# A change to a kernel

A Trainium2 kernel in raw Bass. Each change is traced through the code before it is run; then its result is given, and at the end why.

## The inputs

From the reference program:

~~~python
kernel_name = 'mk_decoder_preln_d4_seqx_r8_a0a6e4'
~~~

The reference program's inputs, by name, type and shape:

~~~text
x: float32 [16, 128, 128]
ctx_1024: float32 [16, 128, 128]
fside_SxS2_0: float32 [128, 128]
L0_attn_W_attn: float32 [128, 384]
L0_attn_W_proj: float32 [128, 128]
L0_xattn_ifgate_w: float32 [16, 384]
L0_xattn_ifgate_b: float32 [16]
L0_xattn_outnorm_w: float32 [128]
L0_ffn_w_gate: float32 [128, 8]
L0_ffn_w_noise: float32 [128, 8]
L0_ffn_Wd: float32 [8, 128, 64]
L0_ffn_bd: float32 [8, 64]
L0_ffn_Wu: float32 [8, 64, 128]
L0_ffn_bu: float32 [8, 128]
L1_attn_rotation_params: float32 [16, 8]
L1_attn_entangle_params: float32 [16, 8]
L1_xattn_ln_g: float32 [128]
L1_xattn_ln_b: float32 [128]
L1_xattn_cln_g: float32 [128]
L1_xattn_cln_b: float32 [128]
L1_xattn_Wq: float32 [128, 1024]
L1_xattn_Wkv: float32 [128, 128]
L1_xattn_Wo: float32 [1024, 128]
L1_xattn_Wff1: float32 [128, 1024]
L1_xattn_Wff2: float32 [512, 128]
L1_ffn_W1: float32 [512, 128]
L1_ffn_b1: float32 [512]
L1_ffn_W2: float32 [128, 512]
L1_ffn_b2: float32 [128]
L1_ffn_scale: float32 []
L2_attn_W_in: float32 [128, 512]
L2_attn_conv_w: float32 [256, 1, 4]
L2_attn_conv_b: float32 [256]
L2_attn_W_x: float32 [256, 96]
L2_attn_W_dt: float32 [64, 256]
L2_attn_b_dt: float32 [256]
L2_attn_A_log: float32 [256, 16]
L2_attn_D_param: float32 [256]
L2_attn_W_out: float32 [256, 128]
L2_xattn_W_q: float32 [128, 1024]
L2_xattn_W_k: float32 [128, 1024]
L2_xattn_W_v: float32 [128, 1024]
L2_xattn_W_out: float32 [1024, 128]
L2_xattn_b_out: float32 [128]
L2_ffn_w_gate: float32 [352, 128]
L2_ffn_w_up: float32 [352, 128]
L2_ffn_w_down: float32 [128, 352]
L3_attn_Wq: float32 [128, 512]
L3_attn_bq: float32 [512]
L3_attn_Wk: float32 [128, 512]
L3_attn_bk: float32 [512]
L3_attn_Wv: float32 [128, 512]
L3_attn_bv: float32 [512]
L3_attn_Wo: float32 [512, 128]
L3_attn_bo: float32 [128]
L3_attn_alpha: float32 [8, 64]
L3_attn_aug_param: float32 [1, 8, 64]
L3_attn_ln_scale: float32 [128]
L3_attn_ln_bias: float32 [128]
L3_xattn_w: float32 [1, 1, 128]
L3_xattn_u: float32 [1, 1, 128]
L3_ffn_gate_w: float32 [14, 128]
L3_ffn_w1: float32 [14, 128, 256]
L3_ffn_b1: float32 [14, 256]
L3_ffn_w2: float32 [14, 256, 128]
L3_ffn_b2: float32 [14, 128]
~~~

## The kernel

This version passes the check below. Parts that the changes do not touch are left out, as marked.

~~~python
from contextlib import ExitStack
import numpy as np
import concourse.bass as bass
from concourse import mybir
from concourse.alu_op_type import AluOpType as ALU
F32 = mybir.dt.float32
BF16 = mybir.dt.bfloat16
U32 = mybir.dt.uint32
I32 = mybir.dt.int32
ACT = mybir.ActivationFunctionType
AX = mybir.AxisListType
P = 128
NB = 16
D = 128
QUAD = 4
NQ = NB // QUAD
TOK = NB * P
QT = QUAD * P
# ... lines 19 to 71 left out
        self.nc, self.G, self.tag, self.stack, self.sems = nc, G, tag, ExitStack(), []
# ... lines 73 to 106 left out
def row_stats(nc, s, src, eps, twice=False):
    HALF = NB // 2
# ... lines 109 to 123 left out
        both, apart, spread, apart2 = (small[:, n, bs] for n in range(4))
# ... lines 125 to 151 left out
def variances(nc, dve, own, done, G, bs, eps, twice, link=None):
    st, both, apart, spread = (G.st[:, bs], *(G.spread[:, n, bs] for n in range(3)))
# ... lines 154 to 162 left out
    nc.vector.tensor_scalar(G.rs[:, bs], apart, 1.0 / D, eps, ALU.mult, ALU.add).then_inc(done, 1)
def scales(nc, pool, own, done, G, bs, eps, twice):
    rs, rs2, var, neg_half = G.rs[:, bs], G.rs2[:, bs], G.var[:, bs], G.neg_half[:, bs]
    power = nc.gpsimd.tensor_tensor(rs, rs, neg_half, ALU.pow)
    if not twice:
        power.then_inc(done, 1)
# ... lines 169 to 175 left out
    nc.gpsimd.tensor_tensor(rs, rs, rs2, ALU.mult).then_inc(done, 1)
def normal(ops, G, b):
    return ops.tensor_scalar(G.xn[:, b, :], G.x[:, b, :], G.mean[:, b:b + 1], G.rs[:, b:b + 1], ALU.subtract, ALU.mult)
def keep_clock(nc, G, bank, n):
    for _ in range(n):
        nc.tensor.matmul(G.ps[:, bank, :], G.ident_bf[:], G.mask_kq_bf[:].unsqueeze(1).broadcast_to([P, 4, P]), start=True, stop=True)
class Ahead:
    def __init__(self, nc, G, s, first=NB - QUAD, twice=False, eps=1e-5):
        self.nc, self.G, self.first, self.twice, self.eps = nc, G, first, twice, eps
# ... lines 185 to 187 left out
        G.begun = self
# ... lines 189 to 193 left out
    def scales(self, pool):
        pool.wait_ge(self.ready, 1)
        scales(self.nc, pool, self.own_pool, self.scaled, self.G, slice(0, self.first), self.eps, self.twice)
# ... lines 197 to 210 left out
class Rest:
    def __init__(self, nc, G, s, begun):
        self.nc, self.G, self.first, self.applied, self.twice, self.eps = nc, G, begun.first, begun.applied, begun.twice, begun.eps
# ... lines 214 to 216 left out
    def variances(self, dve):
        variances(self.nc, dve, self.own, self.ready, self.G, self.bs, self.eps, self.twice)
    def scales(self, pool):
        pool.wait_ge(self.ready, 1)
        scales(self.nc, pool, self.own_pool, self.scaled, self.G, self.bs, self.eps, self.twice)
    def share(self, b, me):
        return (b % QUAD == QUAD - 1) == bool(me)
    def early(self, eng, ops, me, q=None):
        for b in range(self.applied, self.first):
            if self.share(b, me) and q in (None, b // QUAD):
                normal(ops, self.G, b).then_inc(self.normed[me], 1)
    def late(self, eng, ops, me, q=None):
        eng.wait_ge(self.scaled, 1)
        for b in range(self.first, NB):
            if self.share(b, me) and q in (None, b // QUAD):
                normal(ops, self.G, b).then_inc(self.normed[me], 1)
    def wait_normed(self, pe, q):
        for me in range(2):
            after(pe, self.normed[me], sum(self.share(b, me) for b in range(self.applied, QUAD * (q + 1))))
class Lead:
    def __init__(self, nc, G, s, weights, banks, gT=None, bT=None):
        self.nc, self.G, self.weights, self.banks, self.gT, self.bT = nc, G, weights, banks, gT, bT
        self.spent, G.spent = G.spent, []
        for handle in G.cleared:
            nc.release_semaphore(handle)
        G.cleared = []
        begun, G.begun = G.begun, None
# ... lines 244 to 251 left out
        nc, G = self.nc, self.G
# ... lines 253 to 258 left out
    def scalar(self, act, q):
        nc, G = self.nc, self.G
        act.wait_ge(self.turned, q + 1)
        dst, bank = G.xnT[:, q * QUAD:(q + 1) * QUAD, :], heads4(G.ps[:, self.banks[q], :])
        if self.gT is None:
            nc.scalar.copy(dst, bank).then_inc(self.stored, 1)
        else:
            nc.scalar.activation(dst, bank, ACT.Identity, bias=self.bT, scale=self.gT).then_inc(self.stored, 1)
# ... lines 267 to 273 stand in the diff
        src, begun, G.begun = (lambda b: G.x[:, b, :]), G.begun, None
    first, G.started = not G.started, True
    spent, G.spent = G.spent, []
    for handle in G.cleared:
        nc.release_semaphore(handle)
    G.cleared = []
    with Scope(nc, G, f"ln_{tag}") as s:
        if begun is None:
            mean, rs, rstd, stats_of, rstd_of = row_stats(nc, s, src, eps, twice)
# ... lines 283 to 287 left out
        def _(sp):
            if first:
                load_rest(nc, G, sp)
            if fetch:
                for group in EARLY:
                    sp.wait_ge(G.loaded[group], 16)
                sp.dma_start(G.pack[fetch], G.aps[fetch]).then_inc(G.loaded[fetch], 16)
            clear_spent(nc, G, sp, spent)
            for group in (weights, *more) if weights else ():
                sp.wait_ge(G.loaded[group], 16)
        @block.vector
        def _(dve):
# ... lines 300 to 318 left out
            if also:
                dve.wait_ge(G.loaded[weights], 16)
                also(dve)
        @block.gpsimd
        def _(pool):
# ... lines 324 to 332 left out
            if also_pool:
                also_pool(pool)
        @block.tensor
        def _(pe):
            if first:
# ... lines 338 to 344 stand in the diff
                    rest.wait_normed(pe, q)
# ... lines 346 to 365 left out
def wide_attention(nc, G, cfg, gT=None, bT=None):
    U, DV, HALF = 2, 64, 4
    STEPS = NB * U
# ... lines 369 to 372 left out
    with Scope(nc, G, cfg.tag) as s:
# ... lines 374 to 386 left out
        (b_made, b_set, x_ready, p_made, q_set, k_set, v_set, scored, bias_added, maxed, exped, inverted, normed, turned,
         copied, summed, o_copied, out_made, added) = (s.sem(n) for n in (
             "b_made", "b_set", "x_ready", "p_made", "q_set", "k_set", "v_set", "scored", "bias_added", "maxed", "exped",
# ... lines 390 to 392 left out
        engine = {name: eng for name, _, _, _, eng in cfg.proj}
# ... lines 394 to 399 left out
        def due(D, late):
            found = [(name, D // U + ahead_of) for name, parity, late_, ahead_of, _ in cfg.proj if (parity, late_) == (D % U, late)]
            return [(name, b) for name, b in found if b < NB] if D < STEPS else []
        def finished(D):
            b = (D - 4) // U
            return b if D >= 4 and D % U == 0 and b < NB else None
        order = [(name, 0) for name in first]
        for D in range(STEPS + 3):
# ... lines 408 to 429 left out
        def _(pe):
# ... lines 431 to 448 left out
            def scores(D):
                b, u = D // U, D % U
                pe.wait_ge(q_set, U * b + u + 1)
                pe.wait_ge(k_set, U * b + u + 1 if own else b + 1)
# ... lines 453 to 469 left out
            def times_v(D):
                b, u = D // U, D % U
                pe.wait_ge(copied, 2 * D + 2)
                pe.wait_ge(v_set, U * b + u + 1 if own else b + 1)
# ... lines 474 to 486 left out
            def finish(b):
                pe.wait_ge(o_copied, U * (b + 1))
# ... lines 489 to 547 left out
        def _(act):
# ... lines 549 to 553 left out
            def exponentials(D, n):
# ... lines 555 to 561 left out
                ins.then_inc(exped, 1)
# ... lines 563 to 591 left out
        def _(dve):
            def maximum(D, n):
# ... lines 594 to 597 left out
                if cfg.bias:
                    values = biased[:, D % 2, n, :]
                    nc.vector.tensor_tensor(values, S_of(D, n), cfg.bias(D % U, n), ALU.add).then_inc(bias_added, 1)
# ... lines 601 to 606 left out
            def invert(D, n):
                dve.wait_ge(exped, 2 * D + n + 1)
                after(dve, normed, 2 * (D - 2) + n + 1)
                nc.vector.reciprocal(recip[:, D % 2, n, :], row_sum[:, D % 2, n, :]).then_inc(inverted, 1)
            def add(b):
                dve.wait_ge(out_made, b + 1)
                if cfg.b_out is not None and b % QUAD == 0:
                    dve.wait_ge(x_ready, b // QUAD + 1)
                nc.vector.tensor_tensor(G.x[:, b, :], G.x[:, b, :], ring("out", b)[:, 0:P], ALU.add).then_inc(added, 1)
                if ahead:
                    dve.wait_ge(added, b + 1)
                    ahead.stats(b)
# ... lines 619 to 679 left out
def narrow_attention(nc, G, tag, w=None, q_scale=None, prepare=None):
    H, DH, U, VP = 16, 8, 2, 32
    SCALE = DH ** -0.5
    STEPS = NB * U
    projected = w is not None
# ... lines 685 to 688 left out
    first, G.started = not G.started, True
    with Scope(nc, G, tag) as s:
# ... lines 691 to 713 left out
        Q, K, V, E = (slice(n * P, (n + 1) * P) for n in range(4))
        block = s.block()
        at = lambda t: (t // U, t % U)
        s_bank = lambda t: 2 * (t % 2)
# ... lines 718 to 728 left out
        def _(pe):
# ... lines 730 to 752 left out
            def turn(t):
                if projected:
                    pe.wait_ge(evened, t + 1)
                else:
                    pe.wait_ge(exped, t + 1)
# ... lines 758 to 783 left out
            def finish(b):
# ... lines 785 to 790 left out
                else:
                    pe.wait_ge(o_copied, U * (b + 1))
# ... lines 793 to 797 left out
            if projected:
                for _ in range(6):
                    nc.tensor.matmul(G.ps[:, O_BANK, 0:P], G.c["ident"], G.c["decay"], start=True, stop=True)
            lead.needs(pe)
            lead.tensor(pe, 0)
            if projected:
                project(0)
                pe.wait_ge(consts, 1)
                keep_clock(nc, G, O_BANK, 4)
            else:
                lead.tensor(pe, 1)
                keep_clock(nc, G, X_BANK, 10)
            for t in range(STEPS + OUT_LAG + 1):
                b, s_ = at(t)
                if t < STEPS:
                    scores(t)
                if not projected and t < OUT_LAG:
                    keep_clock(nc, G, X_BANK, 5)
# ... lines 816 to 819 left out
                if not projected and t < 2:
                    lead.tensor(pe, 2 + t)
# ... lines 822 to 827 stand in the diff
                        lead.wait(pe, NB - 1)
                    times_v(t - V_LAG)
                v = t - OUT_LAG
                if 0 <= v < STEPS and v % U == U - 1:
                    finish(v // U)
        @block.scalar
        def _(act):
            def take(b):
# ... lines 836 to 838 left out
                after(act, scored, U * (b - 1))
# ... lines 840 to 842 left out
                after(act, summed, U * (b - 3))
                heads = G.ps[:, X_BANK, V].rearrange("p (i j d) -> p j i d", i=4, j=4)
                nc.scalar.copy(v_heads[:, b % 4], heads).then_inc(p_taken, 1)
            def take_o(t):
                b, s_ = at(t)
                if projected:
                    if s_ == U - 1:
# ... lines 850 to 862 left out
            for t in range(STEPS + V_LAG + 1):
                b, s_ = at(t)
                if t < STEPS:
# ... lines 866 to 873 left out
                    ins.then_inc(exped, 1)
# ... lines 875 to 880 left out
                if V_LAG <= t < STEPS + V_LAG:
                    take_o(t - V_LAG)
        @block.vector
        def _(dve):
            def sums(t):
                dve.wait_ge(exped, t + 1)
# ... lines 887 to 900 left out
            def add(b):
                dve.wait_ge(out_made, b + 1)
                nc.vector.tensor_tensor(G.x[:, b, :], G.x[:, b, :], G.ps[:, X_BANK, E], ALU.add).then_inc(added, 1)
# ... lines 904 to 912 left out
            if prepare:
                lead.needs(dve)
                prepare(dve)
# ... lines 916 to 932 left out
            for t in range(STEPS + OUT_LAG + 1):
                b, s_ = at(t)
                if t < STEPS:
                    dve.wait_ge(scored, t + 1)
                    after(dve, exped, t - 1)
                    nc.vector.tensor_reduce(neg_max[:, t % 2, :], by_head(S_of(t), 8), AX.X, ALU.max, negate=True).then_inc(maxed, 1)
                if projected and 1 <= t < STEPS + 1:
                    sums(t - 1)
                if projected and t < 2:
                    lead.rest.late(dve, nc.vector, 0, t + 1 + t)
# ... lines 943 to 949 stand in the diff
                    dve.wait_ge(turned, v + 1)
                    after(dve, summed, v - 1)
                    if projected:
                        nc.vector.tensor_tensor(probsT[:, v % 2, :, :], by_head(T_all, 8),
                                                G.c["decay"].unsqueeze(1).broadcast_to([P, 8, P]), ALU.mult).then_inc(copied, 1)
                    else:
                        nc.vector.tensor_copy(probsT[:, v % 2, :, :], by_head(T_all, 8)).then_inc(copied, 1)
                v = t - OUT_LAG
# ... lines 958 to 963 stand in the diff
            def keys(b):
# ... lines 965 to 967 left out
                else:
                    lead.wait(pool, b)
                    source = G.xnT[:, b, :]
                after(pool, scored, U * (b - 1))
# ... lines 972 to 975 left out
                if not projected:
                    after(pool, summed, U * (b - 3))
# ... lines 978 to 985 left out
            for t in range(STEPS + OUT_LAG + 1):
                b, s_ = at(t)
                if projected and 0 < t <= STEPS:
# ... lines 989 to 996 left out
                if t == (STEPS if projected else DONE):
# ... lines 998 to 1004 left out
def l1_attn(nc, G):
    w = G.w["l1_attn"]
    with Scope(nc, G, "l1_attn_in") as s:
        q_scale = s.sb("q_scale", [P, 1])
        own = s.sem("own")
        def prepare(dve):
            nc.vector.scalar_tensor_tensor(q_scale[:], w["rot"], 8 ** -0.5, w["ent"], ALU.mult, ALU.mult).then_inc(own, 1)
            dve.wait_ge(own, 1)
        narrow_attention(nc, G, "l1_attn", q_scale=q_scale[:], prepare=prepare)
class Wkv:
    SCANS, PIECES = 4, 8
    def __init__(self, nc, G, s):
        self.nc, self.G, self.w = nc, G, G.w["l3_rwkv"]
# ... lines 1018 to 1031 left out
    def scalar(self, act, t):
        nc, G = self.nc, self.G
        if t == 0:
            act.wait_ge(G.loaded["ctxT"], 16)
# ... lines 1036 to 1039 left out
        quad = slice(t // 4 * QUAD, (t // 4 + 1) * QUAD)
        if t % 4 == 1:
            nc.scalar.activation(self.ek[:, quad, 1:1 + P], G.ctxT[:, quad, :], ACT.Exp).then_inc(self.ek_set, 1)
        else:
            nc.scalar.activation(self.cur[:, quad, :], G.ctxT[:, quad, :], ACT.Exp, bias=self.w["u"]).then_inc(self.cur_set, 1)
    def decay(self, pool):
        nc, keep = self.nc, self.keep
        for rows in (self.ek, self.ekv):
            nc.gpsimd.memset(rows[:, :, 0:1], 0.0)
            nc.gpsimd.memset(rows[:, :, 1 + P:2 + P], 0.0)
        link = Link(pool, self.zeroed)
        link(nc.gpsimd.memset(keep[:], 0.0))
        link(nc.gpsimd.memset(keep[:, :, 1:1 + P], 1.0))
        pool.wait_ge(self.ew_set, 1)
        flat = keep[:].rearrange("p b t -> p (b t)")
        nc.gpsimd.tensor_scalar(flat, flat, self.ew[:, 0:1], None, ALU.mult)
    def gpsimd(self, pool, t, wait_keys):
        nc, G = self.nc, self.G
        if t == 0:
            self.decay(pool)
        if t % 2 == 0 and 2 <= t <= 4 * NQ:
# ... lines 1061 to 1066 left out
            else:
                pool.wait_ge(self.cur_set, q + 1)
                nc.gpsimd.tensor_tensor(self.cur_v[:, quad, :], self.cur[:, quad, :], G.ctxT[:, quad, :], ALU.mult).then_inc(self.own_set, 1)
# ... lines 1070 to 1101 left out
        quad = slice(q * QUAD, (q + 1) * QUAD)
# ... lines 1103 to 1105 left out
        quad = slice(q * QUAD, (q + 1) * QUAD)
# ... lines 1107 to 1117 left out
def l1_xattn(nc, G):
# ... lines 1119 to 1127 left out
    LAST = NQ - 1
# ... lines 1129 to 1165 left out
            def add(q):
                dve.wait_ge(out_made, q + 1)
                x = G.x[:, q * QUAD:(q + 1) * QUAD, :]
                nc.vector.tensor_tensor(x, x, heads4(G.ps[:, OUT[q % 2], :]), ALU.add).then_inc(added, 1)
                dve.wait_ge(added, q + 1)
# ... lines 1171 to 1207 left out
        self.nc, self.G, self.w = nc, G, G.w["l2_mamba"]
# ... lines 1209 to 1220 left out
        nc, G = self.nc, self.G
# ... lines 1222 to 1224 left out
        nc, G, TAPS = self.nc, self.G, self.TAPS
# ... lines 1226 to 1231 left out
        nc, G = self.nc, self.G
# ... lines 1233 to 1236 left out
        nc, G, w, NS = self.nc, self.G, self.w, self.NS
# ... lines 1238 to 1253 left out
        nc, G = self.nc, self.G
# ... lines 1255 to 1266 left out
def l1_ffn(nc, G, kept):
# ... lines 1268 to 1270 left out
    with Scope(nc, G, "l1_ffn") as s:
# ... lines 1272 to 1315 left out
        def _(pe):
            def prepare(q):
# ... lines 1318 to 1407 left out
            def add(q):
                dve.wait_ge(out_made, q + 1)
                dve.wait_ge(biased, q + 1)
                x = G.x[:, q * QUAD:(q + 1) * QUAD, :]
                nc.vector.tensor_tensor(x, x, heads4(G.ps[:, OUT[q % 2], :]), ALU.add).then_inc(added, 1)
# ... lines 1413 to 1459 left out
def l2_xattn(nc, G):
    w = G.w["l2_xattn"]
    with Scope(nc, G, "l2_xattn_in") as s:
        bias = s.sb("bias", [P, 16, P])
        own = s.sem("own")
        def prepare(dve, u):
# ... lines 1466 to 1474 left out
def top_two(nc, dve, own, G, logits, top8, work, gates, n, nb=NB, link=None):
# ... lines 1476 to 1480 left out
    same, rank, more, keep = (work[:, j, :, :] for j in range(4))
# ... lines 1482 to 1496 left out
def l0_mlstm_and_moe(nc, G):
    wm = G.w["l0_moe"]
    E, CH = 8, 4
    w = G.w["l0_mlstm"]
    H, DH, CAP, EPS = 8, 16, 15.0, 5e-5
# ... lines 1502 to 1504 left out
    with Scope(nc, G, "l0_mlstm") as s:
# ... lines 1506 to 1520 left out
        decay = s.sb("decay", [P, 2, H, P])
# ... lines 1522 to 1527 left out
        (prepared, gates_made, gates_set, logs_set, own, own_pool, rows_set, floor_set, cols_turned,
         cols_set, spread, high_set, high_taken, split_set, q_ready, e_made, s_made, exped, multiplied, summed, o_copied,
         o_turned, o_read, squared, ms_set, rrms_set, evened, added, half_set) = (s.sem(n) for n in (
             "prepared", "gates_made", "gates_set", "logs_set", "own", "own_pool", "rows_set",
             "floor_set", "cols_turned", "cols_set", "spread", "high_set", "high_taken", "split_set", "q_ready",
             "e_made", "s_made", "exped", "multiplied", "summed", "o_copied", "o_turned", "o_read", "squared", "ms_set", "rrms_set",
# ... lines 1534 to 1548 left out
        (n_ready, n_scaled, n_normed, n_turned, n_stored, rated, less_set, less_exped, picked_set, gates_turned, gates_stored,
         m_blank, split3, made, relued, m_multiplied, out_made, m_added, c_normed, c_turned, c_stored) = (s.sem(n) for n in (
             "n_ready", "n_scaled", "n_normed", "n_turned", "n_stored", "rated", "less_set", "less_exped", "picked_set", "gates_turned",
             "gates_stored", "m_blank", "split3", "made", "relued", "m_multiplied", "out_made", "m_added", "c_normed", "c_turned",
             "c_stored"))
        context = G.ctx1.rearrange("p b (h d) -> p b h d", h=8)[:, :, :, 0:DH]
        def prepare(dve):
# ... lines 1556 to 1559 left out
            wg = w["wg"].rearrange("p (a g h) -> p a g h", a=3, g=2)
            fourfold = lambda a: a.unsqueeze(2).broadcast_to([P, 2, 4, H])
            steps = lambda a: a.rearrange("p g (k c) -> p g k c", c=40)[:, :, :, 0:H]
            nc.vector.tensor_copy(steps(wq[:]), fourfold(wg[:, 0, :, :]))
            nc.vector.tensor_tensor(steps(wkv[:]), fourfold(wg[:, 1, :, :]), fourfold(wg[:, 2, :, :]), ALU.add)
# ... lines 1565 to 1568 left out
        def prepare_split(dve):
# ... lines 1570 to 1574 left out
                nc.vector.memset(rows[R3:P, :], 0.0)
            nc.vector.tensor_copy(thrice[:], G.c["ident"].rearrange("p (q k) -> p q k", q=NQ).unsqueeze(2)
# ... lines 1577 to 1588 stand in the diff
        def _(pe):
            for gate in (1, 0):
                for k in range(4):
                    for weights_of, tokens in ((wq, G.xnT), (wkv, G.ctxT)):
                        for j in range(4):
                            mm = nc.tensor.matmul(G.ps[32 * j:32 * j + 32, G_BANK[gate], 0:P], weights_of[:, gate, 32 * k:32 * k + 32], tokens[:, 4 * j + k, :],
                                                  start=k == 0 and weights_of is wq, stop=k == 3 and weights_of is wkv, skip_group_check=True)
                mm.then_inc(gates_made, 1)
# ... lines 1597 to 1602 stand in the diff
                                          q_pair[rows, b, :, :], start=True, stop=True)
                if b == NB - 2:
# ... lines 1605 to 1614 stand in the diff
                    nc.tensor.matmul(G.ps[:, R_BANK, :], G.ident_bf[:], G.mask_kq_bf[:].unsqueeze(1).broadcast_to([P, 4, P]),
                                     start=True, stop=True)
            score(0)
            pe.wait_ge(gates_set, 1)
            keep_clock(6)
# ... lines 1620 to 1629 left out
            for part in range(2):
                for n in range(2):
                    keep_clock(2)
# ... lines 1633 to 1635 left out
            keep_clock(4)
            pe.wait_ge(floor_set, 1)
            nc.tensor.transpose(G.ps[:, 6, 0:P], floor_row[:], G.c["ident"]).then_inc(cols_turned, 1)
            def exponents(b):
                if b == 0:
                    pe.wait_ge(split_set, 2)
                after(pe, exped, b)
# ... lines 1643 to 1674 left out
            def turn_tokens(q):
                pe.wait_ge(n_normed, QUAD * (q + 1))
                pe.wait_ge(gates_stored, q)
                for j in range(QUAD):
                    mm = nc.tensor.transpose(G.ps[:, N_BANK, j * P:(j + 1) * P], G.xn[:, q * QUAD + j, :], G.c["ident"])
# ... lines 1680 to 1686 stand in the diff
            def turn_gates(q):
                pe.wait_ge(picked_set, q + 1)
# ... lines 1689 to 1694 left out
            def make(q, c):
                pe.wait_ge(n_stored, q + 1)
                pe.wait_ge(gates_stored, q + 1)
                if (q, c) == (0, 0):
                    pe.wait_ge(exped, NB)
# ... lines 1700 to 1702 left out
                nc.tensor.matmul(G.ps[:, bank, :], wm["wd"][:, c * P:(c + 1) * P], G.xnT[:, quad(q), :], start=True, stop=True)
                nc.tensor.matmul(G.ps[:, bank + 1, :], spread3[:, c * P:(c + 1) * P], gatesT3[:, q % 2, :], start=True, stop=True)\
                  .then_inc(made, 1)
            def give(q):
                pe.wait_ge(m_multiplied, CH * (q + 1))
                after(pe, m_added, q)
                for j in range(QUAD):
                    tok = slice(j * P, (j + 1) * P)
                    for c in range(CH):
                        nc.tensor.matmul(G.ps[:, Y_BANK, tok], gated[:, q % 2, c, tok], wm["wu"][:, c * P:(c + 1) * P],
# ... lines 1713 to 1723 left out
            for b in range(NB):
                exponents(b)
# ... lines 1726 to 1731 stand in the diff
            turn_gates(0)
            for q in range(NQ):
# ... lines 1734 to 1742 left out
                if q + 1 < NQ:
                    rate(q + 1)
# ... lines 1745 to 1749 left out
        def _(act):
# ... lines 1751 to 1778 left out
            def take_tokens(q):
                act.wait_ge(n_turned, q)
                nc.scalar.copy(G.xnT[:, quad(q), :], heads4(G.ps[:, N_BANK, :])).then_inc(n_stored, 1)
            for b in range(NB):
                act.wait_ge(e_made, b + 1)
                after(act, multiplied, b - 1)
                nc.scalar.activation(decay[:, b % 2, :, :].rearrange("p (k h) t -> p k (h t)", k=2), G.ps[:, 0:2, :],
                                     ACT.Exp).then_inc(exped, 1)
# ... lines 1787 to 1790 left out
            def exponentials(q):
                act.wait_ge(less_set, q + 1)
# ... lines 1793 to 1798 left out
            def relu(q, c):
                act.wait_ge(made, CH * q + c + 1)
                after(act, m_multiplied, CH * q + c - 1)
                nc.scalar.activation(hidden[:, c % 2, :], G.ps[:, M_BANK[c % 2], :], ACT.Relu, bias=wm["bd"][:, c:c + 1])\
                  .then_inc(relued, 1)
            def store_context(q):
                act.wait_ge(c_turned, q + 1)
                nc.scalar.activation(G.wkv[:, quad(q), :], heads4(G.ps[:, C_BANK, :]), ACT.Identity,
                                     bias=G.w["l1_xattn"]["cln_b"], scale=G.w["l1_xattn"]["cln_g"]).then_inc(c_stored, 1)
# ... lines 1808 to 1826 left out
        def _(dve):
# ... lines 1828 to 1869 left out
            def spreads(q):
                link.catch()
                variances(nc, dve, own, n_ready, G, quad(q), 1e-5, False, link)
            def normals(q):
                dve.wait_ge(n_scaled, q + 1)
# ... lines 1875 to 1884 stand in the diff
            def share(q):
                dve.wait_ge(less_exped, q + 1)
                link(nc.vector.tensor_tensor(gates[:], gates[:], weight[:], ALU.mult))
                link(nc.vector.tensor_reduce(total[:], gates[:], AX.X, ALU.add))
                link(nc.vector.reciprocal(total[:], total[:]))
                link(nc.vector.tensor_scalar(total[:], total[:], 0.5, None, ALU.mult))
                link(nc.vector.tensor_tensor(gates[:], gates[:], along(total[:], [P, QUAD, E]), ALU.mult))
                after(dve, gates_turned, q)
                for n in range(2):
                    link(nc.vector.tensor_copy(gates3[:, :, n, :], gates[:]))
                    link(nc.vector.tensor_tensor(gates[:], gates[:], gates3[:, :, n, :], ALU.subtract))
                nc.vector.tensor_copy(gates3[:, :, 2, :], gates[:]).then_inc(picked_set, 1)
# ... lines 1897 to 1901 left out
            def add(q):
                dve.wait_ge(out_made, q + 1)
                nc.vector.tensor_tensor(G.x[:, quad(q), :], G.x[:, quad(q), :], heads4(G.ps[:, Y_BANK, :]), ALU.add).then_inc(m_added, 1)
                dve.wait_ge(m_added, q + 1)
# ... lines 1906 to 1917 stand in the diff
                dve.wait_ge(s_made, b + 1)
                after(dve, summed, b - 1)
# ... lines 1920 to 1934 stand in the diff
            normals(1)
# ... lines 1936 to 1942 left out
            choose(1)
            close(PAIRS - 4)
            share(1)
            close(PAIRS - 3)
            spreads(2)
# ... lines 1948 to 1954 left out
            choose(2)
            close(PAIRS - 2)
            share(2)
            close(PAIRS - 1)
            spreads(3)
# ... lines 1960 to 1965 left out
            choose(3)
            for b in range(NB)[quad(0)]:
                ahead.stats(b)
            share(3)
# ... lines 1970 to 1984 left out
        def _(pool):
            nc.gpsimd.memset(minus_half[:], -0.5).then_inc(half_set, 1)
            for q in range(NQ):
# ... lines 1988 to 1992 left out
                nc.gpsimd.tensor_tensor(q_pair[:, quad(q), :, :], G.xnT[:, quad(q), :].unsqueeze(2).broadcast_to([P, QUAD, 2, P]),
# ... lines 1994 to 1998 left out
            link(nc.gpsimd.tensor_copy(bu_rest[:], full(G, "l0_moe", "bu")))
# ... lines 2000 to 2020 left out
def l2_mamba(nc, G, kept):
# ... lines 2022 to 2026 left out
    LAST = NQ * NS - 1
# ... lines 2028 to 2033 left out
    with Scope(nc, G, "l2_mamba") as s:
# ... lines 2035 to 2070 left out
        def _(pe):
# ... lines 2072 to 2081 left out
            def z_branch(q, half):
# ... lines 2083 to 2086 left out
                nc.tensor.matmul(G.ps[:, X_BANK[half], :], w["w_in"][:, (2 + half) * P:(3 + half) * P],
                                 G.xnT[:, q * QUAD:(q + 1) * QUAD, :], start=True, stop=True).then_inc(z_made, 1)
# ... lines 2089 to 2094 left out
            def x_step(q):
                for half in range(2):
                    mm = nc.tensor.matmul(G.ps[:, XD_BANK, :], w["w_x"][:, half * P:(half + 1) * P], xc[:, half, :, :],
                                          start=half == 0, stop=half == 1)
                mm.then_inc(xd_made, 1)
# ... lines 2100 to 2145 left out
            keep_clock(nc, G, 5, 5)
# ... lines 2147 to 2151 left out
            keep_clock(nc, G, 4, 6)
            x_bc(0, 1)
            x_bc(0, 0)
            x_step(0)
# ... lines 2156 to 2160 left out
            spread_c(0)
            for t in range(LAST + 1):
# ... lines 2163 to 2168 stand in the diff
                    add_state(t - 2, 0)
                if n >= 3 or (n == 0 and q > 0):
# ... lines 2171 to 2186 left out
                if q + 1 < NQ:
# ... lines 2188 to 2190 left out
                        convolve(q + 1, *order[first + 1])
                    if n == 10:
# ... lines 2193 to 2199 stand in the diff
                    if n == 13:
                        take_high(q + 1, 1)
# ... lines 2202 to 2204 left out
            keep_clock(nc, G, BC_BANK, 3)
            project_out(NQ - 1, 0)
            project_out(NQ - 1, 1)
            keep_clock(nc, G, BC_BANK, 6)
        @block.scalar
        def _(act):
# ... lines 2211 to 2232 left out
            def take_xd(q):
                act.wait_ge(xd_made, q + 1)
                after(act, dt_made, 2 * q)
                after(act, out_made, 2 * (q - 1))
                nc.scalar.copy(xd, G.ps[:, XD_BANK, :]).then_inc(xd_copied, 1)
# ... lines 2238 to 2241 left out
            def decay(t, half):
                q, n = at(t)
                act.wait_ge(tanh_set, 2 * q + half + 1)
                after(act, (h0_set, h1_set)[half], t)
                nc.scalar.activation(bank4(DA_BANK[half])[:, :, 1:], th[:, q % 2, half, :, 1:], ACT.Exp,
                                     scale=a_scale[:, half, n:n + 1], bias=a_bias[:, half, n:n + 1]).then_inc((dA0_set, dA1_set)[half], 1)
            def copy_b(t):
                if both_on_dve(t):
                    return
                act.wait_ge(b_made, t + 1)
                after(act, dBx1_pool, pool_fed(t) - 1)
                nc.scalar.copy(b_sb[:, pool_fed(t) % 2, :, :], bank4(B_BANK)).then_inc(b_copied, 1)
# ... lines 2254 to 2263 left out
            take_xd(0)
# ... lines 2265 to 2268 left out
            copy_b(0)
            act.wait_ge(zeroed, 1)
            decay(0, 0)
# ... lines 2272 to 2287 stand in the diff
                if n == 2:
                    branch_z(q, 1)
                    branch_z(q, 0)
                if q + 1 < NQ:
                    if n in (6, 9):
# ... lines 2293 to 2300 stand in the diff
        def _(dve):
            def step_size(q, half):
# ... lines 2303 to 2330 left out
            def scan(t, half):
                if half == 0:
                    dve.wait_ge(dBx0_set, t + 1)
                elif both_on_dve(t):
# ... lines 2335 to 2350 left out
            def add(q):
                dve.wait_ge(out_made, 2 * (q + 1))
                x = G.x[:, q * QUAD:(q + 1) * QUAD, :]
                nc.vector.tensor_tensor(x, x, bank4(OUT_BANK), ALU.add).then_inc(added, 1)
# ... lines 2355 to 2426 left out
def fp4(nc, link, src, out, work, small, done):
# ... lines 2428 to 2440 left out
    v.tensor_tensor(out, blocks(scaled), along(scale, [P, n, FP4]), ALU.mult).then_inc(done, 1)
def l2_ffn_and_l3(nc, G):
    wf, w, we = G.w["l2_ffn"], G.w["l3_attn"], G.w["l3_moe"]
    I, IC = 352, [(0, 128), (128, 128), (256, 96)]
    H, DH, CH = 8, 64, 4
    E, EC = 14, 2
    LAST = NQ - 1
    with Scope(nc, G, "l23") as s:
# ... lines 2449 to 2459 left out
        x_step = h_step[:, 0:QT]
        xqT = s.sb("xqT", [P, QT])
        decay = s.sb("decay", [P, CH])
# ... lines 2463 to 2482 left out
        both, apart, spread, mean, ve, rs = (small[:, n, :] for n in range(6))
# ... lines 2484 to 2501 left out
        nothing = s.sb("nothing", [P, D])
# ... lines 2503 to 2537 left out
        G.stored = True
# ... lines 2539 to 2555 left out
        quad = lambda q: slice(q * QUAD, (q + 1) * QUAD)
# ... lines 2557 to 2560 left out
        def _(sp):
            def load_rows(q):
                sp.wait_ge(scattered, 16 * 2 * QUAD * (q + 1))
                after(sp, rows_up, GROUPS * (q - 1))
                if q == 0:
                    sp.wait_ge(s_made, NQ)
# ... lines 2567 to 2597 left out
        def _(pe):
# ... lines 2599 to 2697 left out
            def attend(q):
# ... lines 2699 to 2710 left out
                mm.then_inc(s_made, 1)
# ... lines 2712 to 2754 left out
            def rate(q):
                pe.wait_ge(m_copied, q + 1)
                after(pe, less_max, q)
                after(pe, biased, q - 1)
                if q == 0:
                    pe.wait_ge(G.loaded["l3_moe"], 16)
                for j in range(QUAD):
                    mm = nc.tensor.matmul(G.ps[:, B_BANK, j * E:(j + 1) * E], G.xnT[:, q * QUAD + j, :], we["gate"], start=True, stop=True)
                mm.then_inc(rated, 1)
# ... lines 2764 to 2869 left out
        def _(act):
# ... lines 2871 to 2885 left out
            def take_attended(q):
                act.wait_ge(t_turned, q + 1)
                nc.scalar.copy(G.xnT[:, quad(q), :], heads4(G.ps[:, N_BANK, :])).then_inc(t_copied, 1)
# ... lines 2889 to 2905 left out
            def attend(q):
# ... lines 2907 to 2910 left out
                act.wait_ge(s_made, q + 1)
# ... lines 2912 to 2916 left out
                nc.scalar.activation(probs[:], probs[:], ACT.Exp, scale=DH ** -0.5).then_inc(exped, 1)
# ... lines 2918 to 2939 left out
            def take_tokens(q):
                act.wait_ge(m_turned, q + 1)
                nc.scalar.copy(G.xnT[:, quad(q), :], heads4(G.ps[:, M_BANK, :])).then_inc(m_copied, 1)
# ... lines 2943 to 2950 left out
            def choose(q, m):
                if m == 0:
                    act.wait_ge(owners_set, q + 1)
                    act.reg_load(numbers, owners[0:1, q, :])
                after(act, y_made, PAIRS * (q - 1) + (FIXED + m) // 2 + 1)
                e = act.snap(numbers[m], min_val=0, max_val=E - 1)
                nc.scalar.copy(chosen[:, m, :], we["experts"][:, bass.ds(e * X, X)]).then_inc(chosen_set, 1)
# ... lines 2958 to 2966 left out
            nc.scalar.activation(decay[:], w["alpha"], ACT.Sigmoid).then_inc(dec_set, 1)
# ... lines 2968 to 3008 left out
        def _(dve):
# ... lines 3010 to 3034 left out
            def scale_up(out_, scaled, scale, done):
                nc.vector.tensor_tensor(out_, blocks(scaled), along(scale, [P, scale.shape[1], FP4]), ALU.mult).then_inc(done, 1)
# ... lines 3037 to 3091 left out
            def spreads(q, ready):
                for b in range(NB)[quad(q)]:
                    link.note(nc.vector.bn_stats(G.st[:, b, :, :].rearrange("p a c -> p (a c)"), G.x[:, b, :]))
                link.catch()
                variances(nc, dve, own, ready, G, quad(q), 1e-5, False, link)
# ... lines 3097 to 3111 left out
            def shares(q):
                dve.wait_ge(exped, q + 1)
# ... lines 3114 to 3131 left out
            def below_max(q):
                dve.wait_ge(rated, q + 1)
# ... lines 3134 to 3360 left out
        def _(pool):
# ... lines 3362 to 3421 left out
            def fetch(q):
# ... lines 3423 to 3511 left out
def load_rest(nc, G, sp):
    for group in LAYOUT:
        if group == "l0_mlstm":
            sp.dma_start(G.ctxT[:], G.aps["ctxT"]).then_inc(G.loaded["ctxT"], 16)
            sp.dma_start(G.ctx1, G.aps["ctx1"]).then_inc(G.loaded["ctx1"], 16)
# ... lines 3517 to 3541 left out
        G = State()
        def sb(name, shape, dt=F32):
            return stack.enter_context(nc.sbuf_tensor(name, shape, dt))
        G.x = sb("x", [P, NB, D])
        G.xn = sb("xn", [P, NB, D])
        G.xnT = sb("xnT", [P, NB, P])
        G.ctxT = sb("ctxT", [P, NB, P])
        G.ctx1_flat = sb("ctx1", [P, NB * 8 * 17 + 16])
        G.ctx1 = G.ctx1_flat[:, 0:NB * 8 * 17].rearrange("p (b k) -> p b k", b=NB)
        G.odd_at = G.ctx1_flat[:, 0:TOK]
        G.wkv = sb("wkv", [P, NB, P])
        G.wkv_rows = G.ctxT
        G.aps, G.out = aps, out
        G.st = sb("st", [P, NB, 2, 3])
        G.spread = sb("spread", [P, 3, NB])
        G.mean, G.rs, G.rs2, G.var, G.neg_half = (sb(name, [P, NB]) for name in ("mean", "rs", "rs2", "var", "neg_half"))
        G.ones = sb("ones", [P, 512])
        G.ident_bf = sb("ident_bf", [P, P], BF16)
        G.rows3_bf = sb("rows3_bf", [P, 32], BF16)
        G.mask_qk_bf = sb("mask_qk_bf", [P, P], BF16)
        G.mask_kq_bf = sb("mask_kq_bf", [P, P], BF16)
# ... lines 3563 to 3576 left out
        G.c = G.w["const"]
        G.c["ones_row"] = G.ones[0:1, 0:P]
        G.ps = stack.enter_context(nc.psum_tensor("ps", [P, 8, 512], F32))
# ... lines 3580 to 3586 left out
def constants():
# ... lines 3588 to 3592 left out
    decay = np.where(back >= 0, values[np.clip(back, 0, P - 1)], 0.0)
# ... lines 3594 to 3617 left out
def laid_out(a):
    wa = a["L0_attn_W_attn"]
    L = {"const": constants()}
    L["l0_attn"] = dict(wq=wa[:, :128], wk=wa[:, 128:256], wv=wa[:, 256:], wo=heads_by_residue(a["L0_attn_W_proj"]))
    gates = a["L0_xattn_ifgate_w"]
    L["l0_mlstm"] = dict(wg=by_rows(gates.T), bias=np.tile(a["L0_xattn_ifgate_b"].reshape(2, 8), (1, NB)).T,
# ... lines 3624 to 3666 left out
def host_arrays(a):
# ... lines 3668 to 3672 left out
    ctx1 = np.ones((P, NB, 8, 17), np.float32)
# ... lines 3674 to 3686 left out
~~~

## The check

Each version is built for the chip and then run in the instruction-level simulator with its race detector on. The run must end, and the outputs must be finite and agree with the reference within bounds. A version can fail by a data race, a semaphore race, a deadlock, NaN or inf, wrong values, a read of memory that it has not written, or a refusal by the build. The simulator fills memory that was never written with NaN and refuses most reads of bytes that still belong to an earlier tile.

## Change 1, to the kernel above

~~~diff
--- before.py
+++ after.py
@@ -267,7 +267,7 @@
     def wait(self, eng, b):
         eng.wait_ge(self.stored, b // QUAD + 1)
 def layernorm(nc, G, tag, weights, src=None, outT=None, eps=1e-5, gT=None, bT=None, also=None, also_act=None,
-              also_pool=None, also_pe=None, fetch=None, more=(), twice=False):
+              also_pool=None, also_pe=None, fetch=None, more=(), twice=False, warm=False):
     outT = G.xnT if outT is None else outT
     begun = None
     if src is None:
@@ -338,7 +338,11 @@
                 pe.wait_ge(G.loaded["const"], 16)
             if also_pe:
                 also_pe(pe)
+            if warm:
+                keep_clock(nc, G, NQ, 4)
             for q in range(NQ):
+                if warm and q > 0:
+                    keep_clock(nc, G, NQ, 3)
                 if begun is None:
                     pe.wait_ge(normed, QUAD * (q + 1))
                 else:
@@ -822,6 +826,9 @@
                 if T_LAG <= t < STEPS + T_LAG:
                     if t == T_LAG:
                         lead.wait(pe, QUAD)
+                    if projected and t > STEPS:
+                        pe.wait_ge(exped, STEPS - 1)
+                        keep_clock(nc, G, s_bank(STEPS - 2), 4)
                     turn(t - T_LAG)
                 if V_LAG <= t < STEPS + V_LAG:
                     if t == V_LAG:
@@ -943,7 +950,7 @@
                 if projected and t == 0:
                     lead.rest.late(dve, nc.vector, 0, 2)
                 done = t - OUT_LAG
-                if projected and 0 <= done < STEPS and done % U == U - 1:
+                if projected and t < STEPS and 0 <= done < STEPS and done % U == U - 1:
                     add(done // U)
                 if T_LAG <= t < STEPS + T_LAG:
                     v = t - T_LAG
@@ -958,6 +965,8 @@
                 if 0 <= v < STEPS and v % U == U - 1:
                     if not projected:
                         normalize(v // U)
+                    elif t >= STEPS:
+                        add(v // U)
                     seen(v // U)
         @block.gpsimd
         def _(pool):
@@ -1577,12 +1586,12 @@
                                   .broadcast_to([P, NQ, 3, 32]))
             for n in range(2):
                 nc.vector.memset(minus[:, n, 0:32 * (n + 1)], 0.0)
-        layernorm(nc, G, "l0_mlstm", "l0_mlstm", more=("ctxT", "ctx1", "l0_moe", "l1_xattn"), also=prepare)
+        layernorm(nc, G, "l0_mlstm", "l0_mlstm", more=("ctxT", "ctx1", "l0_moe", "l1_xattn"), also=prepare, warm=True)
         ahead = Ahead(nc, G, s)
         c_mean, c_rs, c_rstd, c_stats, c_scales = row_stats(nc, s, lambda b: context[:, b, :, :], 1e-5)
         E_BANK, S_BANK, O_BANK, R_BANK, G_BANK = (0, 1), (2, 3, 4, 5), 6, 7, (6, 7)
         M_BANK, Y_BANK, N_BANK, C_BANK = (0, 2), 4, 5, 7
-        l_at = lambda q: G.ps[:, 2 if q == 0 else 6, 2 * P:2 * P + QUAD * E]
+        l_at = lambda q: G.ps[:, 1 if q == 0 else 6, 2 * P:2 * P + QUAD * E]
         quad = lambda q: slice(q * QUAD, (q + 1) * QUAD)
         block = s.block()
         @block.tensor
@@ -1597,6 +1606,8 @@
             def score(b):
                 pe.wait_ge(q_ready, b // QUAD + 1)
                 after(pe, multiplied, b)
+                if b == NB - 1:
+                    pe.wait_ge(n_stored, 1)
                 for r in range(4):
                     rows = slice(32 * r, 32 * r + 32)
                     mm = nc.tensor.matmul(G.ps[:, S_BANK[r], 0:2 * P], G.ctxT[rows, b, :],
@@ -1605,10 +1616,6 @@
                     pe.wait_ge(n_normed, QUAD)
                     for j in range(QUAD):
                         mm = nc.tensor.transpose(G.ps[:, 4 + j // 2, (2 + j % 2) * P:(3 + j % 2) * P], G.xn[:, j, :], G.c["ident"])
-                if b == NB - 1:
-                    pe.wait_ge(n_stored, 1)
-                    for j in range(QUAD):
-                        mm = nc.tensor.matmul(l_at(0)[:, j * E:(j + 1) * E], G.xnT[:, j, :], wm["wg"], start=True, stop=True)
                 mm.then_inc(s_made, 1)
             def keep_clock(n):
                 for _ in range(n):
@@ -1680,7 +1687,10 @@
                 mm.then_inc(n_turned, 1)
             def rate(q):
                 pe.wait_ge(n_stored, q + 1)
-                pe.wait_ge(less_set, q)
+                if q == 0:
+                    pe.wait_ge(exped, NB)
+                else:
+                    pe.wait_ge(less_set, q)
                 for j in range(QUAD):
                     mm = nc.tensor.matmul(l_at(q)[:, j * E:(j + 1) * E], G.xnT[:, q * QUAD + j, :], wm["wg"], start=True, stop=True)
                 mm.then_inc(rated, 1)
@@ -1726,6 +1736,8 @@
                 if b > 0:
                     times_v(b - 1)
                     score(b)
+                if b == NB - 1:
+                    rate(0)
                 if b > 1:
                     turn(b - 2)
             times_v(NB - 1)
@@ -1875,10 +1887,7 @@
                 for b in range(NB)[quad(q)]:
                     normal(nc.vector, G, b).then_inc(n_normed, 1)
             def choose(q):
-                if q == 0:
-                    dve.wait_ge(s_made, NB)
-                else:
-                    dve.wait_ge(rated, q)
+                dve.wait_ge(rated, q + 1)
                 link(nc.vector.tensor_copy(logits[:].rearrange("p b e -> p (b e)"), l_at(q)))
                 top_two(nc, dve, own, G, logits[:], top8[:], work[:], gates[:], E, QUAD, link)
                 nc.vector.tensor_tensor(less[:], logits[:], along(top8[:, :, 0], [P, QUAD, E]), ALU.subtract).then_inc(less_set, 1)
@@ -1906,12 +1915,6 @@
             for b in range(NB):
                 if b == NB - 3:
                     normals(0)
-                if b == NB - 2:
-                    dve.wait_ge(s_made, b + 1)
-                    nc.vector.tensor_copy(G.xnT[:, quad(0), :].rearrange("p (n b) t -> p n (b t)", n=2), G.ps[:, 4:6, 2 * P:4 * P])\
-                      .then_inc(n_stored, 1)
-                if b == NB - 1:
-                    choose(0)
                 if b >= 4 and b % 2 == 0:
                     normalize((b - 4) // 2)
                 dve.wait_ge(exped, b + 1)
@@ -1920,15 +1923,21 @@
                 nc.vector.tensor_tensor(weights[:, b % 2, :, :].rearrange("p (r i) t -> p r (i t)", r=4), G.ps[:, 2:6, 0:2 * P],
                                         decay[:, b % 2, :, :].rearrange("p (r i) t -> p r (i t)", r=4), ALU.mult)\
                   .then_inc(multiplied, 1)
+                if b == NB - 4:
+                    spreads(0)
+                if b == NB - 2:
+                    nc.vector.tensor_copy(G.xnT[:, quad(0), :].rearrange("p (n b) t -> p n (b t)", n=2), G.ps[:, 4:6, 2 * P:4 * P])\
+                      .then_inc(n_stored, 1)
+                if b == NB - 1:
+                    choose(0)
                 if b >= 5 and b % 2 == 1:
                     moments((b - 5) // 2)
+                if b == NB - 1:
+                    share(0)
                 if b >= 9 and b % 2 == 1:
                     close((b - 9) // 2)
-                if b == 11:
-                    spreads(0)
                 if b > 1:
                     normal_context(b - 2)
-            share(0)
             spreads(1)
             normalize(PAIRS - 2)
             gate(0, 0)
@@ -2163,6 +2172,8 @@
                 q, n = at(t)
                 if t < LAST:
                     spread_b(t + 1)
+                if n == 12 and q + 1 < NQ:
+                    x_step(q + 1)
                 if t < 2:
                     lead.tensor(pe, 2 + t)
                 if n == 3:
@@ -2193,7 +2204,6 @@
                         x_bc(q + 1, 1)
                     if n == 11:
                         x_bc(q + 1, 0)
-                        x_step(q + 1)
                     if n == 12:
                         take_high(q + 1, 0)
                         steps(q + 1, 0)
@@ -2272,16 +2282,18 @@
             copy_c(0)
             for t in range(LAST + 1):
                 q, n = at(t)
+                if t < LAST:
+                    copy_b(t + 1)
+                decay(t, 1)
                 if q + 1 < NQ:
                     if n in (12, 13):
                         take_high(q + 1, n - 12)
                     if n == 14:
                         take_bc(q + 1)
                 if t < LAST:
-                    copy_b(t + 1)
-                decay(t, 1)
-                if t < LAST:
                     decay(t + 1, 0)
+                    if n == 12 and q + 1 < NQ:
+                        take_xd(q + 1)
                     copy_c(t + 1)
                 if t < 2:
                     lead.scalar(act, 2 + t)
@@ -2293,8 +2305,6 @@
                         branch_x(q + 1, {6: 1, 9: 0}[n])
                     if n in (7, 9):
                         tangent_x({7: 1, 9: 0}[n])
-                    if n == 11:
-                        take_xd(q + 1)
                     if n in (12, 13):
                         tanh(q + 1, n - 12)
         @block.vector
~~~

### Trace

1. The hunks in order.
 - `layernorm` gains `warm`; with it PE writes PSUM bank `NQ` = 4, four times before the quad loop and three times before q = 1, 2, 3.
 - `narrow_attention`, PE: with `projected and t > STEPS`, a wait `exped >= STEPS - 1`, then four matmuls into `s_bank(STEPS - 2)`.
 - `narrow_attention`, DVE: `add` for t >= STEPS moves behind the `copied` instruction (two hunks).
 - `l0_mlstm`: `warm=True`; `l_at(0)` goes from bank 2 to bank 1, columns 256..287.
 - `score(NB-1)`: the `n_stored` wait moves ahead of the score matmuls, and the logits matmuls leave.
 - `rate(0)` is new, behind `exped >= NB`, called after `score(NB-1)`.
 - `choose(q)` waits `rated >= q + 1`.
 - DVE loop: the xnT copy, `choose(0)`, `share(0)` and `spreads(0)` move.
 - `l2_mamba`, PE: `x_step(q+1)` from n = 11 to early n = 12.
 - `l2_mamba`, ACT: `copy_b(t+1)` and `decay(t,1)` go ahead of `take_high`/`take_bc`; `take_xd(q+1)` goes to n = 12 behind `decay(t+1,0)`.

2. Warm matmuls. Operands are `ident_bf` and `mask_kq_bf`, bf16 SBUF, 128 x 512 output, exactly one bank. Are they written? The first `narrow_attention` already runs `keep_clock` after `pe.wait_ge(consts, 1)`, and this layernorm comes in a later scope. Does bank 4 hold something live? The transposes' bank is on a left-out line; the use of `NQ` fits banks 0..3 for q = 0..3. `also=prepare` shows only SBUF copies and adds in its printed lines. The matmuls carry no increment, so no count moves. Nothing printed reads bank 4 here.

3. Tail matmuls of `narrow_attention`. STEPS = 32, `s_bank(30)` = 2 * 0 = 0. The guard needs 32 < t < 32 + T_LAG. Who read banks 0 and 1 last? The scores of t = 30: DVE with `neg_max` (`maxed`), then the ACT exponential. `exped >= 31` is the exponential of t = 30. Can that increment come before the max has read? The exponential uses `neg_max`, so it follows `maxed`; its wait line is left out. Scores of t = 31 lie in banks 2 and 3, which the new writes leave alone. `turn` in projected mode waits `evened`, on a higher count than this exponential or on the same one, so the wait adds no cycle. Closed.

4. `add` behind `copied`. Take t = 32: `done` = v = 32 - OUT_LAG. Old order on DVE when v is odd: `add`, wait `turned`, copy. New, when v is odd: wait `turned`, copy, `add`, `seen`. Every odd v still gets exactly one `add`: t < STEPS at the old place, t >= STEPS at the new. Could the copy wait for the add? PE runs `turn(t - T_LAG)` and `times_v` before `finish(v // U)` in the same trip, so `turned` precedes `out_made` for that trip. A PE wait for an earlier `added` is met by the preceding trip. The copy's other wait, `after(dve, summed, v - 1)`, is on an earlier `times_v`. Does the later read of `G.ps[:, X_BANK, E]` meet a new PE write? Projections end with the blocks, before t = 32, and the new matmuls use bank 0. `seen(b)` still follows `add(b)`. Closed.

5. The xnT copy for quad 0. `score(14)` ends with transposes into banks 4 and 5, columns 256..511, and `mm.then_inc(s_made, 1)` on the last of them. The Trainium skill's TensorE page says matmuls complete in program order, so `s_made >= 15` covers all four. DVE at b = 14 does `dve.wait_ge(s_made, b + 1)` = 15, multiplies, then copies. Now `multiplied` reaches 15 before the copy is done. Can `score(15)` write banks 4 and 5 while the copy reads them? Under `after(pe, multiplied, 15)` alone it could, and the PSUM page makes a shared bank x quadrant an error even with disjoint columns. The new line `pe.wait_ge(n_stored, 1)` stands before those matmuls and closes it. Can ACT give that first `n_stored`? `take_tokens(1)` needs `n_turned` from a PE instruction after this wait. No.

6. Is `score(14)` reachable? It waits `n_normed >= 4`, from `normals(0)` at DVE b = 13, which waits `n_scaled >= 1` from the pool, fed by `spreads(0)`. That now runs at b = 12 after `multiplied`, still before b = 13. Is the order against the pool's other work kept? `moments(3)` is at b = 11 and `moments(4)` at b = 13; `spreads(0)` stays between them. Only `normal_context(9)`, `normalize(4)` and the b = 12 multiply now precede it. The pool's lines are left out, but the feeding order of moments is unchanged.

7. `rate(0)` into bank 1. Last user: ACT reads `G.ps[:, 0:2, :]` for b = 15 and increments `exped` to 16 = NB; `pe.wait_ge(exped, NB)` is met only then. `exponents(15)` comes before `score(15)`, so PE has issued what ACT needs; ACT's `after(act, multiplied, 14)` is already met. xnT quad 0 is ordered by `n_stored >= 1`. Next writer of bank 1: `make(0, 0)`, through `bank + 1` = 1. It waits `gates_stored >= 1`, which lies behind `picked_set`, `share(0)` and DVE's logits copy. So the 32 logits are read before they are overwritten. No collision.

8. Counts of `rated`. Old: `rate(1..3)` gave 1..3 and `choose(q)` waited q. New: `rate(0..3)` gives 1..4 and `choose(q)` waits q + 1. The printed loop calls `rate(q + 1)` for q + 1 < NQ, so no second `rate(0)` is seen. `less_set` for q >= 1 is unchanged. Bank 6 for l_at(1) is not reached earlier.

9. Does `choose(0)` at b = 15 hang? Before it DVE has done the b = 15 multiply. PE in that trip needs `multiplied >= 15`, `n_stored >= 1` and `exped >= 16`; all come from DVE work before `choose(0)`. `turn(13)` stands behind `rate(0)`, so it cannot block it. `moments(5)`, formerly at the same b, still follows `choose(0)`.

10. `share(0)` waits `less_exped >= 1`, and now precedes `close(3)` and `normal_context(13)`. Must ACT see either of those before `exponentials(0)`? ACT's tail order is left out. The old `share(0)` already preceded `spreads(1)` and `normalize(PAIRS - 2)`, so ACT could not depend on those; only two small items are newly behind. Nothing printed makes ACT wait for them. Buffers: `gates`, `total` and `weight` are used as before, with `link` around each dependent step. This stays an unproved deadlock chance.

11. Mamba, PE. At n = 12, q = 0, `spread_b(t+1)` then `x_step(1)`; previously it followed `x_bc(1, 0)` at n = 11. Both operands `xc` halves are made by then, and `x_step` still precedes `take_high(q+1, 0)` and `steps(q+1, 0)` in the same trip. PE order for XD_BANK against those is kept.

12. Mamba, ACT at n = 12: `copy_b(t+1)`, `decay(t,1)`, `take_high(q+1,0)`, `decay(t+1,0)`, `take_xd(q+1)`. `take_xd` waits `xd_made >= q + 2`, given at the top of PE's trip. Does `take_high` need xd? The names place it with `x_bc` at n = 10 and 11 and `take_bc` at 14, hence with the B and C rows, but its body is left out. PE's `steps` waits for the xd copy, now behind `decay(t+1, 0)`, i.e. `h0_set >= t + 1`, given by DVE `scan(t, 0)`. A cycle needs DVE to run `step_size(q+1, 0)` before `scan(t, 0)` at n = 12. That order is left out. `tanh(q+1, 0)` at the end of ACT's n = 12 allows the harmless order.

13. `take_bc(q+1)` at n = 14 now follows `copy_b(t+1)`, for n = 15. The first use of the new rows is the `spread_b` issued by PE at n = 15, so one trip remains. `copy_b(t+1)`, unless `both_on_dve(t+1)` holds, depends on PE's early `spread_b(t+1)`. Closed as far as printed.

14. Weighing. No printed line gives a race, a wrong count or an unwritten read. The riskiest new access is `score(15)` writing banks 4 and 5 beside DVE's later xnT copy, closed by `pe.wait_ge(n_stored, 1)`; next is `rate(0)` in bank 1, closed by `pe.wait_ge(exped, NB)`. What remains is a possible cycle in the mamba trip n = 12 or around `share(0)`, both on unseen lines. The forecast is that the version passes.

Verdict before the run: it passes the check (chance of passing: 77 in 100).

### Result

The version passed the check.

## Why change 1 passed

A near version failed with a data race:

~~~text
PsumBankConflict: PSUM bank conflict (core 0): PE WRITE(ps) and the earlier DVE READ(ps) both use PSUM bank 4, partitions 0-31, and nothing orders them: the earlier instruction is DVE instruction #357 and engine PE is only synchronized with DVE instructions through #356.
Prior Instruction I-3772 : DVE TensorCopy out=[dt.float32@xnT_set:[[2048, 128], [1, 512]]] in=[dt.float32@ps_set+2304:[[4096, 128], [512, 2], [1, 256]]]  update:S[l0_mlstm_n_stored]++1
[cut]
~~~

From that version to this one:

~~~diff
--- before.py
+++ after.py
@@ -1607,4 +1607,6 @@
                 pe.wait_ge(q_ready, b // QUAD + 1)
                 after(pe, multiplied, b)
+                if b == NB - 1:
+                    pe.wait_ge(n_stored, 1)
                 for r in range(4):
                     rows = slice(32 * r, 32 * r + 32)
~~~

The change most easily breaks at PSUM banks 4 and 5. DVE copies the transposed quad 0 out of `G.ps[:, 4:6, 2 * P:4 * P]`, and this copy now stands after the b = 14 multiply. `score(NB - 1)` writes `G.ps[:, S_BANK[r], 0:2 * P]`, banks 2 to 5. Its `after(pe, multiplied, b)` asks for 15, which the b = 14 multiply supplies before the copy. Before the change the copy stood ahead of that multiply, so the same wait covered it. Now only `pe.wait_ge(n_stored, 1)`, placed ahead of the four matmuls, holds PE back.

The near version lacks just that line, and it raced. The message's read at `ps_set+2304` is 4 * 512 + 256, bank 4 from column 256, and it carries `l0_mlstm_n_stored`: this is that copy, DVE #357. PE was synchronized through #356, likely the b = 14 multiply. The PE write is not named; it is likely the r = 2 matmul of `score(15)`. The `n_stored` wait in `rate(0)` comes after those matmuls.

The columns are disjoint, 0..255 against 256..511. The deciding rule is on the Trainium skill's PSUM page, "PSUM bank collisions raise a hardware error": two engines may not use one bank and quadrant at once, even at disjoint columns. The message enforces it by bank and partitions.

The trace in hindsight. The forecast was right, and step 5 decided it: it foresaw the bank 4 and 5 overlap under `multiplied` alone and named the wait that closes it.

Step 9 is false where it says "all come from DVE work before `choose(0)`": `exped` is incremented by the ACT exponentials; only `multiplied` and this `n_stored` come from DVE.

Steps 2, 3, 4, 6, 10, 11, 12 and 13 rested partly on left-out lines. In step 3 "on a higher count" needs the unprinted `T_LAG`.

The pass settles, for the simulated run, the doubts of step 10 about `share(0)` and of step 12 about a cycle: neither deadlocks.

To carry over. When a PSUM read is moved behind the instruction whose semaphore releases the next writer of that bank, check that the writer also waits on the read's own semaphore, or on a count that can come only after the read, before its first matmul into that bank, even if the columns are disjoint.
